# A change to a kernel

A Trainium2 kernel in Tile. Each change is traced through the code before it is run; then its result is given, and at the end why.

## The inputs

From the reference program:

~~~python
kernel_name = 'mk_hybrid_d2_jaxref_r4_2a8d07'
~~~

The reference program's inputs, by name, type and shape:

~~~text
L0_attn_a_x: float32 [2, 2048, 256]
L0_attn_a_W_in: float32 [256, 512]
L0_attn_a_W_xproj: float32 [256, 128]
L0_attn_a_W_dt: float32 [64, 256]
L0_attn_a_b_dt: float32 [256]
L0_attn_a_W_out: float32 [256, 256]
L0_attn_a_b_out: float32 [256]
L0_attn_a_W_res: float32 [256, 32]
L0_attn_a_A_log: float32 [16]
L0_attn_b_attn_W: float32 [256, 512]
L0_attn_b_attn_b: float32 [512]
L0_attn_b_freq_W: float32 [512, 64]
L0_attn_b_freq_b: float32 [64]
L0_attn_b_out_W: float32 [128, 256]
L0_attn_b_out_b: float32 [256]
L0_attn_b_proj_W: float32 [256, 256]
L0_attn_b_proj_b: float32 [256]
L0_attn_b_identity: float32 [256]
L0_ffn_slot_init: float32 [64, 256]
L0_ffn_w1: float32 [512, 128]
L0_ffn_b1: float32 [128]
L0_ffn_w2: float32 [128, 64]
L0_ffn_b2: float32 [64]
L0_ffn_tau: float32 [1]
L0_ffn_Wih: float32 [768, 256]
L0_ffn_Whh: float32 [768, 256]
L0_ffn_bih: float32 [768]
L0_ffn_bhh: float32 [768]
L0_ffn_wq: float32 [256, 64]
L0_ffn_bq: float32 [64]
L0_ffn_wk: float32 [256, 64]
L0_ffn_bk: float32 [64]
L0_ffn_wv: float32 [256, 256]
L0_ffn_bv: float32 [256]
L0_ffn_ln_g: float32 [256]
L0_ffn_ln_b: float32 [256]
L0_ffn_wvp: float32 [256, 256]
L0_ffn_bvp: float32 [256]
L0_ffn_wo: float32 [256, 256]
L0_ffn_bo: float32 [256]
L1_attn_a_W_in: float32 [1024, 256]
L1_attn_a_conv_w: float32 [512, 4]
L1_attn_a_conv_b: float32 [512]
L1_attn_a_k_ssm: float32 [512, 1024]
L1_attn_a_D_skip: float32 [512]
L1_attn_a_W_out: float32 [256, 512]
L1_attn_b_Wq: float32 [256, 256]
L1_attn_b_Wk: float32 [256, 256]
L1_attn_b_Wv: float32 [256, 256]
L1_attn_b_Wo: float32 [256, 256]
L1_ffn_W1: float32 [1024, 256]
L1_ffn_b1: float32 [1024]
L1_ffn_W2: float32 [256, 1024]
L1_ffn_b2: float32 [256]
~~~

## The kernel

This version passes the check below. Parts that the changes do not touch are left out, as marked.

~~~python
import math
from contextlib import ExitStack
import concourse.bass as bass
import concourse.tile as tile
from concourse import mybir
from concourse.bass import ds
from concourse.masks import make_causal_mask, make_identity
from concourse._compat import with_exitstack
F32 = mybir.dt.float32
AF = mybir.ActivationFunctionType
ALU = mybir.AluOpType
AX = mybir.AxisListType
PSUM = bass.MemoryType.PSUM
DRAM = bass.MemoryType.DRAM
P = 128
B, S, D = 2, 2048, 256
NT = B * S
NI = NT // P
NB = S // P
CH = 512
NCH = NT // CH
LN_EPS = 1e-5
N = 16
TS = 16
SUBS = 4
CSCALE = 2.0**30
SMALL = 1e-10
MAG_EPS = 1e-8
LN10 = math.log(10.0)
LOG_EXP = "natural_log_exp_and_others"
MAGIC = 12582912.0
TWO_PI_HI = 6.28125
TWO_PI_LO = 2.0 * math.pi - TWO_PI_HI
PI_BELOW = 3.1415925
L_CONV = 1024
TOEP = L_CONV + P
KREV = 1280
MASKED = -1e30
BF16 = mybir.dt.bfloat16
HALF = P // 2
GROUPS = 32
TG = 16
F32R = mybir.dt.float32r
def new(pool, shape, name, **kw):
    return pool.tile(list(shape), F32, name=name, tag=name, **kw)
class Kernel:
    def __init__(self, tc, ins):
        self.tc, self.nc, self.a = tc, tc.nc, ins
    def constants(self, pool):
        nc = self.nc
        self.ident = new(pool, [P, P], "ident")
        make_identity(nc, self.ident)
        self.ones1 = new(pool, [1, P], "ones1")
        nc.vector.memset(self.ones1, 1.0)
    def load(self, pool, name, shape=None, pat=None, eng=None, **kw):
        ap = self.a[name]
        if pat is not None:
            ap = ap.rearrange(pat, **kw)
        t = new(pool, shape or ap.shape, "w_" + name)
        (eng or self.nc.sync).dma_start(out=t, in_=ap)
        return t
    def load_row(self, pool, name):
        return self.load(pool, name, pat="(o n) -> o n", o=1)
    def load_cols(self, pool, name):
        n = self.a[name].shape[0]
        p = min(n, P)
        t = new(pool, [p, n // p], "w_" + name)
        with self.nc.allow_non_contiguous_dma(reason="a short vector"):
            self.nc.sync.dma_start(out=t, in_=self.a[name].rearrange("(k p) -> p k", p=p))
        return t
    def load_bcast(self, pool, name, parts=P):
        n = self.a[name].shape[0]
        t = new(pool, [parts, n], "w_" + name)
        self.nc.sync.dma_start(
            out=t, in_=self.a[name].rearrange("(o n) -> o n", o=1).to_broadcast([parts, n])
        )
        return t
    def rsqrt(self, pool, out, v, name):
        nc = self.nc
        y = new(pool, v.shape, name + "_y")
        nc.scalar.activation(y, v, AF.Sqrt)
        nc.vector.reciprocal(y, y)
        w = new(pool, v.shape, name + "_w")
        nc.vector.tensor_tensor(w, v, y, ALU.mult)
        nc.vector.tensor_tensor(w, w, y, ALU.mult)
        nc.vector.tensor_scalar(w, w, -0.5, 1.5, ALU.mult, ALU.add)
        nc.vector.tensor_tensor(out, y, w, ALU.mult)
    def norm_transpose(self, pool, psum, src, tiles, xT, xtok=None, lo=None):
        nc = self.nc
        G = min(8, len(tiles))
        for g0 in range(0, len(tiles), G):
            group = tiles[g0 : g0 + G]
            xs = [src(i) for i in group]
            mv = new(pool, [P, G, 2], "ln_mv")
            for j, x in enumerate(xs):
                st = new(pool, [P, 6], "ln_st")
                nc.vector.bn_stats(st, x)
                nc.vector.bn_aggr(mv[:, j, :], st)
            ve = new(pool, [P, G], "ln_ve")
            nc.vector.tensor_scalar(ve, mv[:, :, 1], LN_EPS, None, ALU.add)
            rs = new(pool, [P, G], "ln_rs")
            self.rsqrt(pool, rs, ve, "ln")
            for j0 in range(0, G, 2):
                ps = new(psum, [P, 2, 2, P], "ps_tr")
                for j in (j0, j0 + 1):
                    if xtok is None:
                        xn = new(pool, [P, D], "ln_xn")
                    else:
                        xn = xtok[:, group[j], 0:D]
                    nc.vector.tensor_scalar(
                        xn, xs[j], mv[:, j, 0:1], rs[:, j : j + 1], ALU.subtract, ALU.mult
                    )
                    for k in range(2):
                        nc.tensor.transpose(ps[:, j - j0, k, :], xn[:, k * P : (k + 1) * P], self.ident)
                c0 = (g0 + j0) * P
                turned = lambda t: t[:, :, c0 : c0 + 2 * P].rearrange("p k (j t) -> p j k t", j=2)
                if lo is None:
                    nc.scalar.copy(turned(xT), ps)
                else:
                    self.split(pool, ps, turned(xT), turned(lo))
    def add_to_x(self, i, ps):
        self.nc.vector.tensor_tensor(self.x[:, i, :], self.x[:, i, :], ps, ALU.add)
    def scan_tables(self, zs, dtd, dxd, tabd):
        tc, nc = self.tc, self.nc
        with ExitStack() as c:
            wp = c.enter_context(tc.tile_pool(name="sa_w", bufs=1))
            tp = c.enter_context(tc.tile_pool(name="sa_t", bufs=2))
            lp = c.enter_context(tc.tile_pool(name="sa_ln", bufs=3))
            xp = c.enter_context(tc.tile_pool(name="sa_x", bufs=16))
            pp = c.enter_context(tc.tile_pool(name="sa_ps", bufs=4, space=PSUM))
            pt = c.enter_context(tc.tile_pool(name="sa_pt", bufs=2, space=PSUM))
# ... lines 132 to 136 left out
            hp = c.enter_context(tc.tile_pool(name="sa_h", bufs=2))
# ... lines 138 to 141 left out
            def src(i):
                t = new(xp, [P, D], "sa_xi")
                nc.sync.dma_start(out=t, in_=self.a["x"][i * P : (i + 1) * P, :])
                return t
# ... lines 146 to 197 left out
        nc.scalar.activation(e, ps, AF.Abs, bias=bias)
# ... lines 199 to 207 left out
        acc = new(pool, sh, "sp_a")
# ... lines 209 to 213 left out
    def scan(self, y, dtd, dxd, tabd):
        tc, nc = self.tc, self.nc
        V, A, G = nc.vector, nc.scalar, nc.gpsimd
        J, TURN = 64, TG * GROUPS
        with ExitStack() as c:
            cp = c.enter_context(tc.tile_pool(name="sc_c", bufs=1))
            wp = c.enter_context(tc.tile_pool(name="sc_w", bufs=2))
            yp = c.enter_context(tc.tile_pool(name="sc_y", bufs=2))
            pp = c.enter_context(tc.tile_pool(name="sc_ps", bufs=1, space=PSUM))
            py = c.enter_context(tc.tile_pool(name="sc_py", bufs=2, space=PSUM))
            pa = c.enter_context(tc.tile_pool(name="sc_pa", bufs=1, space=PSUM))
# ... lines 225 to 304 left out
            def load(t0, j):
                tc_, ng, dx, cs = tg[j]
                for d, t in ((dtd, ng), (dxd, dx)):
                    for b in range(B):
                        ap = d[:, ds(t0 + b * S, TG), :].rearrange("r t j -> r (t j)")
                        nc.sync.dma_start(
                            out=t[b * 64 : (b + 1) * 64].rearrange("p t j -> p (t j)"),
                            in_=ap.unsqueeze(0).to_broadcast([16, 4, TG * J]),
                        )
            def rows(t0, j):
                A.copy(tg[j][0], tabs[:, :, ds(t0, TG)])
            def picked(j, k2):
                V.tensor_tensor(
                    tg[j][3][:, k2], tg[j][0][:, 2 + k2, :].unsqueeze(2).to_broadcast([P, TG, 8]),
                    pick.rearrange("p b r -> p (b r)").unsqueeze(1).to_broadcast([P, TG, 8]), ALU.mult,
                )
            def decay(j, s0, n, what):
                ng = tg[j][1][:, s0 : s0 + n]
                if what == 0:
                    A.activation(ng, ng, AF.Exp, scale=aneg)
                else:
                    A.activation(ng, ng, AF.Identity, scale=0.125, bias=-0.125)
            def drive(j, k, k2, o):
                A.activation(
                    bx[o][:, k2], tg[j][2][:, k], AF.Identity, scale=tg[j][0][:, k2, k : k + 1],
                    bias=0.0 if k2 else SMALL,
                )
            hc, hd = new(pp, [P, 2], "hc"), new(pp, [P, 2], "hd")
            w = lambda sh, name: new(wp, [P, *sh], name)
            wa = lambda name: new(pa, [P, J], name)
            def step(k, g, before, act_gap, dve_gap):
                tc_, ng, dx, cs = tg[g]
                ng = ng[:, k]
# ... lines 338 to 410 left out
                V.scalar_tensor_tensor(kd[o], kc, 0.5, dl, ALU.mult, ALU.add)
            def project(g, k, yps):
                for k2 in range(2):
                    nc.tensor.matmul(
                        yps[:, k, :], hist[g][:, k, k2], tg[g][3][:, k2, k], start=k2 == 0, stop=k2 == 1
                    )
            def outputs(t0, yps):
                ys = new(yp, [J, B, 4, TG], "ys")
                V.tensor_copy(ys, yps.rearrange("p t (b r) -> p b r t", b=B))
                for r in range(4):
                    nc.sync.dma_start(
                        out=yv[(r % 2) * J : (r % 2 + 1) * J, r // 2, :, ds(t0, TG)], in_=ys[:, :, r]
                    )
# ... lines 424 to 431 left out
            with tc.For_i(0, S, TURN) as iv:
                A.preload_act_table_set(LOG_EXP)
                with tc.manual_schedule():
                    late = None
                    for g in range(GROUPS):
# ... lines 437 to 439 left out
                        def act_gap(k):
                            for k2 in range(2):
                                if k + 1 < TG:
                                    drive(j, k + 1, k2, (k + 1) % 2)
                                else:
                                    drive(nxt, 0, k2, 0)
                            if k == 1:
                                rows(iv + (g + 1) * TG, nxt)
                            if 3 <= k < 11:
                                decay(nxt, (k - 3) // 2 * 4, 4, (k - 3) % 2)
                        def dve_gap(k):
                            if k == 1 and late is not None:
                                outputs(*late)
                            if k in (3, 4):
                                picked(nxt, k - 3)
                        for k in range(TG):
                            def before():
                                if k:
                                    project(j, k - 1, yps)
                                elif late is not None:
                                    project(1 - j, TG - 1, late[1])
# ... lines 461 to 464 left out
    def sublayer_a(self):
        tc, nc = self.tc, self.nc
        with ExitStack() as c:
            dp = c.enter_context(tc.tile_pool(name="a_dram", bufs=1, space=DRAM))
            kp = c.enter_context(tc.tile_pool(name="a_keep", bufs=1))
            tabd = dp.tile([96, NT], F32, name="tabd", tag="tabd")
            dtd = dp.tile([4, NT + TG, 64], F32, name="dtd", tag="dtd")
            dxd = dp.tile([4, NT + TG, 64], F32, name="dxd", tag="dxd")
# ... lines 473 to 480 left out
            pp = c.enter_context(tc.tile_pool(name="a_ps", bufs=4, space=PSUM))
# ... lines 482 to 489 left out
    def open_x(self):
        self.x = new(self.xpool(), [P, NI, D], "x")
    def load_x(self, src):
        xv = src.rearrange("(i p) d -> p i d", p=P)
        for i in range(0, NI, 4):
            self.nc.sync.dma_start(out=self.x[:, i : i + 4, :], in_=xv[:, i : i + 4, :])
    def router_weights(self, pool):
        tc, nc = self.tc, self.nc
        V, A = nc.vector, nc.scalar
# ... lines 499 to 516 left out
        with tc.tile_pool(name="rw_t", bufs=1) as tp, tc.tile_pool(name="rw_ps", bufs=1, space=PSUM) as pp:
# ... lines 518 to 553 left out
    def router(self):
        tc, nc = self.tc, self.nc
        V, A = nc.vector, nc.scalar
        w = self.r
        with ExitStack() as c:
            kp = c.enter_context(tc.tile_pool(name="r_k", bufs=1))
            lp = c.enter_context(tc.tile_pool(name="r_ln", bufs=3))
            tp = c.enter_context(tc.tile_pool(name="r_t", bufs=2))
            pt = c.enter_context(tc.tile_pool(name="r_pt", bufs=2, space=PSUM))
            pp = c.enter_context(tc.tile_pool(name="r_ps", bufs=3, space=PSUM))
            pa = c.enter_context(tc.tile_pool(name="r_pa", bufs=1, space=PSUM))
# ... lines 565 to 619 left out
            for b in range(B):
                rows = slice(b * 64, (b + 1) * 64)
                for i in range(NB):
# ... lines 623 to 626 left out
                    self.add_to_x(b * NB + i, ps[:, :D])
    def transposed(self, pool, pt, t, name):
        ps = new(pt, [P, 2, P], "ps_tr")
        for k in range(2):
            self.nc.tensor.transpose(ps[:, k, :], t[:, k * P : (k + 1) * P], self.ident)
        out = new(pool, [P, 2, P], name)
        self.nc.vector.tensor_copy(out, ps)
        return out
    def slots(self, tp, pp, pt, si_ps):
        nc = self.nc
        V, A = nc.vector, nc.scalar
        w = self.r
        slot = w["slot"]
        def product(lhs, rhs, n, bias=None, n0=0):
            ps = new(pp, [P, CH], "ps")
            o = ps[:, :n]
            if bias is not None:
                nc.tensor.matmul(o, self.ones1, bias, start=True, stop=False)
            for k in range(2):
                nc.tensor.matmul(
                    o, lhs[:, k, :], rhs[:, k, n0 : n0 + n], start=bias is None and k == 0, stop=k == 1
                )
            return o
# ... lines 650 to 690 left out
        ps = new(pt, [P, P], "ps_tr")
# ... lines 692 to 716 left out
    def bias_rows(self, pool, row, name, n):
        nc = self.nc
        V = nc.vector
        t = pool.tile([P, n], BF16, name=name, tag=name)
# ... lines 721 to 723 left out
        for k in range(3):
            piece = pool.tile([1, n], BF16, name=f"{name}_{k}", tag=f"{name}_{k}")
# ... lines 726 to 730 left out
    def sublayer_b(self):
        tc, nc = self.tc, self.nc
        V, A, G = nc.vector, nc.scalar, nc.gpsimd
        TURN, H = 1.0 / (2.0 * math.pi), 64
        with ExitStack() as c:
            kp = c.enter_context(tc.tile_pool(name="b_k", bufs=1))
# ... lines 737 to 740 left out
            ones_b = kp.tile([P, P], BF16, name="b_ones", tag="b_ones")
# ... lines 742 to 757 left out
            def before_first(k):
                n = 2**k
                G.tensor_copy(ab[k % 2][:H, :, 0:n], front[:H, 1:2].unsqueeze(2).to_broadcast([H, B, n]))
            def put(k, b, t, w, ps, move):
                n = 2**k
                wa = min(w, S - n - t)
                if wa > 0:
                    move(0, ab[k % 2][:H, b, t + n : t + n + wa], ps[:H, :wa])
                move(1, ab[k % 2][H:, b, t : t + w], ps[H:, :w])
            with ExitStack() as c2:
                lp = c2.enter_context(tc.tile_pool(name="b_ln", bufs=3))
                xp = c2.enter_context(tc.tile_pool(name="b_x", bufs=1))
                pt = c2.enter_context(tc.tile_pool(name="b_pt", bufs=2, space=PSUM))
                pp = c2.enter_context(tc.tile_pool(name="b_ps", bufs=4, space=PSUM))
# ... lines 772 to 785 left out
                def product(out, lhsT, rhs):
                    for k in range(2):
                        nc.tensor.matmul(out, lhsT(k), rhs(k), start=k == 0, stop=k == 1)
                def turned(w):
                    t = new(xp, [P, 2, P], "b_wT", bufs=2)
                    ps = new(pt, [P, 2, 2, P], "ps_tr")
                    for k in range(2):
                        nc.tensor.transpose(ps[:, 0, k, :], w[:, k * P : (k + 1) * P], self.ident)
                    A.copy(t, ps[:, 0])
                    return t
# ... lines 796 to 817 left out
                    def move(half, out, in_):
                        rows = slice(half * H, (half + 1) * H)
                        if half:
                            V.tensor_scalar(out, in_, front[rows, 0:1], None, ALU.add)
                        else:
                            A.activation(out, in_, AF.Identity, bias=front[rows, 0:1])
# ... lines 824 to 832 left out
            tp = c.enter_context(tc.tile_pool(name="b_t", bufs=3))
            yp = c.enter_context(tc.tile_pool(name="b_y", bufs=12))
            pf = c.enter_context(tc.tile_pool(name="b_pf", bufs=2, space=PSUM))
            pz = c.enter_context(tc.tile_pool(name="b_pz", bufs=4, space=PSUM))
            px = c.enter_context(tc.tile_pool(name="b_px", bufs=2, space=PSUM))
            c.enter_context(tc.manual_schedule(engines={mybir.EngineType.PE}))
            def phases(k, t0, b):
                f = new(pf, [P, CH], "ps_f")
                nc.tensor.matmul(f, total, ab[k % 2][:, b, t0 : t0 + CH], start=True, stop=True)
                return self.sine(tp, f, fb)
            def level(k, t0, b, sc):
                last, out = k == LEVELS - 1, []
                wide = D if last else 3 * P
                for j0 in range(0, 4, 2):
                    mx, zs = new(tp, [P, 2], "b_mx"), []
                    for j in (j0, j0 + 1):
# ... lines 849 to 853 left out
                        V.tensor_reduce(
                            mx[:, j - j0 : j - j0 + 1], z[:, 0:D], AX.X, ALU.max, apply_absolute_value=True
                        )
                        zs.append((b * NB + t0 // P + j, z))
                    V.tensor_scalar(mx, mx, 1e-6, None, ALU.add)
                    V.reciprocal(mx, mx)
                    for j, (i, z) in enumerate(zs):
                        if last:
                            y = new(yp, [P, D], "b_y")
                            V.scalar_tensor_tensor(y, z[:, 0:D], mx[:, j : j + 1], v[:, i, :], ALU.mult, ALU.mult)
                        else:
                            y = new(yp, [P, P], "b_abt")
                            A.activation(y, z[:, D:], AF.Copy, scale=mx[:, j : j + 1])
                        out.append(y)
                return out
            def turn_ab(k, t0, b, ys):
                for j0 in range(0, 4, 2):
                    ps = new(px, [P, D], "ps_x")
                    for j in range(2):
                        nc.tensor.transpose(ps[:, j * P : (j + 1) * P], ys[j0 + j], self.ident)
                    put(
                        k + 1, b, t0 + j0 * P, 2 * P, ps,
                        lambda half, out, in_: A.copy(out, in_) if half else V.tensor_copy(out, in_),
                    )
            def turn_y(y):
                ps = new(px, [P, D], "ps_x")
                for k in range(2):
                    nc.tensor.transpose(ps[:, k * P : (k + 1) * P], y[:, k * P : (k + 1) * P], self.ident)
                yT = new(yp, [P, 2, P], "b_yT")
                A.copy(yT.rearrange("p k t -> p (k t)"), ps)
                return yT
            def project(i, yT):
                ps = new(px, [P, D], "ps_x")
                for k in range(2):
                    nc.tensor.matmul(ps, yT[:, k], pw[:, k], start=k == 0, stop=False)
                nc.tensor.matmul(ps, ones_b, pb, start=False, stop=True)
                self.add_to_x(i, ps)
            LEVELS = S.bit_length() - 1
            todo = [(k, t0, b) for k in range(LEVELS) for t0 in range(S - CH, -1, -CH) for b in range(B)]
            ahead = [phases(*todo[0]), phases(*todo[1])]
            done, ready = None, []
            def turns():
                for args in ready:
                    project(*args)
                del ready[:]
                if done is not None:
                    (k, t0, b), ys = done
                    if k < LEVELS - 1:
                        turn_ab(k, t0, b, ys)
                    else:
                        ready.extend((b * NB + t0 // P + j, turn_y(y)) for j, y in enumerate(ys))
            for g, what in enumerate(todo):
                if what[1:] == (S - CH, 0) and what[0] < LEVELS - 1:
                    before_first(what[0] + 1)
                if g + 2 < len(todo):
                    ahead.append(phases(*todo[g + 2]))
                ys = level(*what, ahead[g])
                turns()
                done = what, ys
            turns()
            done = None
            turns()
    def sine(self, pool, f, bias):
        nc = self.nc
        V, A = nc.vector, nc.scalar
        u = new(pool, [P, CH], "sn_u")
        A.activation(u, f, AF.Identity, bias=bias)
        k = new(pool, [P, CH], "sn_k")
        V.tensor_scalar(k, u, MAGIC, None, ALU.add)
        V.scalar_tensor_tensor(u, k, MAGIC, u, ALU.subtract, ALU.subtract)
        A.activation(u, u, AF.Sin, scale=-2.0 * PI_BELOW)
        return u
    def sublayer_c(self):
        tc, nc = self.tc, self.nc
        V, A, G = nc.vector, nc.scalar, nc.gpsimd
        E, TAPS = 4, L_CONV // P
        Q = P // 4
        W = L_CONV + P + P - Q
        with ExitStack() as c:
            dp = c.enter_context(tc.tile_pool(name="c_dram", bufs=1, space=DRAM))
            yd = dp.tile([E * P, NB, B, P], F32, name="c_yd", tag="c_yd")
            xd = dp.tile([E * P, NT], F32, name="c_xd", tag="c_xd")
            kp = c.enter_context(tc.tile_pool(name="c_k", bufs=1))
            xT = new(kp, [P, 2, NT], "c_xT")
            wi = self.load(kp, "C_W_inT", pat="(k p) n -> p k n", p=P)
            wo = self.load(kp, "C_W_outT", pat="(k p) n -> p k n", p=P)
            cw = self.load(kp, "C_conv_w", pat="(k p) n -> p k n", p=P)
            cb = self.load_cols(kp, "C_conv_b")
            dk = self.load_cols(kp, "C_D_skip")
            xring = [new(kp, [P, P, TAPS + NB, B], f"c_x{j}") for j in range(2)]
            for t in xring:
                G.memset(t[:, :, 0:TAPS], 0.0)
            kb = c.enter_context(tc.tile_pool(name="c_kb", bufs=3))
            kr = self.a["C_krev"]
            def kernels(e, g):
                t = new(kb, [P, 4, W], "toep")
                for r in range(2):
                    first = kr.offset + (e * P + 4 * g + 2 * r) * KREV
                    (nc.scalar if r else nc.sync).dma_start(
                        out=t[r * (P - Q) : r * (P - Q) + Q, 2 * r : 2 * r + 2],
                        in_=bass.AP(kr.tensor, first, [[1, Q], [KREV, 2], [1, W]]),
                    )
                a, b = t[:, 0:2], t[:, 2:4]
                V.tensor_copy(a[Q : 2 * Q, :, 0 : W - Q], a[0:Q, :, Q:W])
                V.tensor_copy(a[2 * Q : P, :, 0 : W - 3 * Q], a[0 : 2 * Q, :, 2 * Q : W - Q])
                A.copy(b[2 * Q : 3 * Q, :, Q:W], b[3 * Q : P, :, 0 : W - Q])
                A.copy(b[0 : 2 * Q, :, 3 * Q : W], b[2 * Q : P, :, Q : W - 2 * Q])
                return t
            with tc.tile_pool(name="c_ln", bufs=2) as lp, tc.tile_pool(name="c_pl", bufs=2, space=PSUM) as pl:
                self.norm_transpose(lp, pl, lambda i: self.x[:, i, :], list(range(NI)), xT)
            tp = c.enter_context(tc.tile_pool(name="c_t", bufs=2))
            xp = c.enter_context(tc.tile_pool(name="c_xin", bufs=3))
            pp = c.enter_context(tc.tile_pool(name="c_ps", bufs=2, space=PSUM))
            pt = c.enter_context(tc.tile_pool(name="c_pt", bufs=1, space=PSUM))
            pc = c.enter_context(tc.tile_pool(name="c_pc", bufs=2, space=PSUM))
            po = c.enter_context(tc.tile_pool(name="c_po", bufs=1, space=PSUM))
            c.enter_context(tc.manual_schedule(engines={mybir.EngineType.PE}))
            last = [None]
            def produce(e, ch):
                b, i0, cs = ch // 4, ch % 4 * 4, slice(ch * CH, (ch + 1) * CH)
                ps = new(pp, [P, CH], "ps")
                for k in range(2):
                    nc.tensor.matmul(ps, wi[:, k, e * P : (e + 1) * P], xT[:, k, cs], start=k == 0, stop=k == 1)
                xin = new(xp, [P, 3 + CH], "c_xi")
                if i0 == 0:
                    V.memset(xin[:, 0:3], 0.0)
                else:
                    V.tensor_copy(xin[:, 0:3], last[0][:, CH : CH + 3])
                A.copy(xin[:, 3:], ps)
                last[0] = xin
                acc = new(tp, [P, CH], "c_acc")
                V.tensor_scalar(acc, xin[:, 0:CH], cw[:, e, 0:1], cb[:, e : e + 1], ALU.mult, ALU.add)
                for j in range(1, 4):
                    V.scalar_tensor_tensor(acc, xin[:, j : j + CH], cw[:, e, j : j + 1], acc, ALU.mult, ALU.add)
                xs = new(tp, [P, CH], "c_xs")
                A.activation(xs, acc, AF.Silu)
                G.dma_start(out=xd[e * P : (e + 1) * P, cs], in_=xs)
                return e, ch, xs
            def turn(e, ch, xs):
                b, i0 = ch // 4, ch % 4 * 4
                ps = new(pt, [P, 4, P], "ps_t")
                for j in range(4):
                    nc.tensor.transpose(ps[:, j, :], xs[:, j * P : (j + 1) * P], self.ident)
                V.tensor_copy(
                    xring[e % 2][:, :, TAPS + i0 : TAPS + i0 + 4, b], ps.rearrange("p j c -> p c j")
                )
            def convolve(e, g, t, ps):
                x = xring[e % 2]
                for m in range(TAPS + 1):
                    for j in range(4):
                        lo = L_CONV - m * P + j // 2 * (P - Q)
                        nc.tensor.matmul(
                            ps[j * 32 : (j + 1) * 32, g % 4, :],
                            x[:, 4 * g + j, TAPS - m : TAPS - m + NB, :].rearrange("p i b -> p (i b)"),
                            t[:, j, lo : lo + P], start=m == 0, stop=m == TAPS,
                        )
            def leave(e, g, ps):
                ys = new(tp, [P, 4, P], "c_ys")
                A.copy(ys, ps[:, :, ::-1])
                rows = slice(e * P + 4 * g, e * P + 4 * g + 16)
                A.dma_start(out=yd[rows].rearrange("(s j) i b t -> (j i b) s t", j=4), in_=ys)
            def finish(e, ch):
                b, i0, cs = ch // 4, ch % 4 * 4, slice(ch * CH, (ch + 1) * CH)
                yc, xs = new(tp, [P, CH], "c_yc"), new(tp, [P, CH], "c_xs")
                G.dma_start(out=yc.rearrange("p (i t) -> p i t", t=P), in_=yd[e * P : (e + 1) * P, i0 : i0 + 4, b])
                G.dma_start(out=xs, in_=xd[e * P : (e + 1) * P, cs])
                ps = new(pp, [P, CH], "ps")
                z0 = E * P + e * P
                for k in range(2):
                    nc.tensor.matmul(ps, wi[:, k, z0 : z0 + P], xT[:, k, cs], start=k == 0, stop=k == 1)
                sz = new(tp, [P, CH], "c_acc")
                A.activation(sz, ps, AF.Silu)
                V.scalar_tensor_tensor(yc, xs, dk[:, e : e + 1], yc, ALU.mult, ALU.add)
                V.tensor_tensor(yc, yc, sz, ALU.mult)
                return e, ch, yc
            def project(e, ch, yc):
                for j0 in range(0, 4, 2):
                    ps = new(po, [P, 2, D], "ps_o")
                    for j in (j0, j0 + 1):
                        nc.tensor.matmul(
                            ps[:, j - j0], yc[:, j * P : (j + 1) * P], wo[:, e, :], start=True, stop=True
                        )
                    i = ch * 4 + j0
                    V.tensor_tensor(self.x[:, i : i + 2, :], self.x[:, i : i + 2, :], ps, ALU.add)
            due = []
            def later(step, *todo):
                for f, args in due:
                    f(*args)
                due[:] = [(step, a) for a in todo]
            for ch in range(NCH):
                t = produce(0, ch)
                later(turn, t)
            later(turn)
            for e in range(E):
                for g in range(P // 4):
                    t = kernels(e, g)
                    if g % 4 == 0:
                        ps = new(pc, [P, 4, P], "ps_c")
                    convolve(e, g, t, ps)
                    if g % 4 == 3:
                        leave(e, g - 3, ps)
                    if g % 4 == 0:
                        work = []
                        if e + 1 < E:
                            work.append((turn, produce(e + 1, g // 4)))
                        if e > 0:
                            work.append((project, finish(e - 1, g // 4)))
                    elif g % 4 == 2:
                        for f, args in work:
                            f(*args)
            for ch in range(NCH):
                t = finish(E - 1, ch)
                later(project, t)
            later(project)
    def ternary_weights(self, pool):
        tc, nc = self.tc, self.nc
        V = nc.vector
        w = self.f = {}
        w["b1"] = self.load_cols(pool, "G_b1")
        w["ones"] = pool.tile([P, P], BF16, name="t_onesb", tag="t_onesb")
        V.memset(w["ones"], 1.0)
        with tc.tile_pool(name="t_t", bufs=1) as tp, tc.tile_pool(name="t_ps", bufs=1, space=PSUM) as pp:
            ones = new(tp, [P, P], "t_ones")
            V.memset(ones, 1.0)
            for n in ("W1T", "W2T"):
                t3 = self.load(tp, "G_" + n, pat="(k p) n -> p k n", p=P)
                w[n] = pool.tile(list(t3.shape), F32R, name="t_" + n, tag="t_" + n)
                t = t3.rearrange("p k n -> p (k n)")
                sm = new(tp, [P, 1], "t_sm")
                V.tensor_reduce(sm, t, AX.X, ALU.add, apply_absolute_value=True)
                ps = new(pp, [P, 1], "t_tot")
                nc.tensor.matmul(ps, ones, sm, start=True, stop=True)
                g = new(tp, [P, 1], "t_g")
                V.tensor_scalar(g, ps, 1.0 / (P * t.shape[1]), 1e-5, ALU.mult, ALU.add)
                V.reciprocal(g, g)
                V.tensor_scalar(t, t, g, MAGIC, ALU.mult, ALU.add)
                V.tensor_scalar(t, t, MAGIC, 1.0, ALU.subtract, ALU.min)
                V.tensor_scalar(w[n].rearrange("p k n -> p (k n)"), t, -1.0, None, ALU.max)
            w["b2"] = self.bias_rows(pool, self.load_row(tp, "G_b2"), "t_b2", D)
    def feed_forward(self, out=None):
        tc, nc = self.tc, self.nc
        V, A = nc.vector, nc.scalar
        w = self.f
        FF = 8
        r32 = lambda pool, shape, name: pool.tile(list(shape), F32R, name=name, tag=name)
        with ExitStack() as c:
            kp = c.enter_context(tc.tile_pool(name="f_k", bufs=1))
            lp = c.enter_context(tc.tile_pool(name="f_ln", bufs=3))
            tp = c.enter_context(tc.tile_pool(name="f_t", bufs=4))
            hp = c.enter_context(tc.tile_pool(name="f_h", bufs=2))
            pt = c.enter_context(tc.tile_pool(name="f_pt", bufs=2, space=PSUM))
            pp = c.enter_context(tc.tile_pool(name="f_ps", bufs=4, space=PSUM))
            po = c.enter_context(tc.tile_pool(name="f_po", bufs=2, space=PSUM))
            xT = [r32(kp, [P, 2, NT], f"f_xT{s}") for s in range(2)]
            self.norm_transpose(lp, pt, lambda i: self.x[:, i, :], list(range(NI)), xT[0], lo=xT[1])
            for ch in range(NCH):
                hT = [r32(hp, [P, FF, CH], f"f_hT{s}") for s in range(2)]
                for f in range(FF):
                    ps = new(pp, [P, CH], "ps")
                    for k in range(2):
                        for s in range(2):
                            nc.tensor.matmul(
                                ps, w["W1T"][:, k, f * P : (f + 1) * P], xT[s][:, k, ch * CH : (ch + 1) * CH],
                                start=k + s == 0, stop=k + s == 2,
                            )
# ... lines 1119 to 1121 left out
                for j in range(4):
                    i = ch * 4 + j
                    ps = new(po, [P, D], "ps_o")
                    for f in range(FF):
                        for s in range(2):
# ... lines 1127 to 1131 left out
                    self.add_to_x(i, ps)
                    if out is not None:
                        nc.sync.dma_start(out=out[i * P : (i + 1) * P, :], in_=self.x[:, i, :])
    def split(self, pool, x, hi, lo, eng=None):
        self.nc.scalar.copy(hi, x)
        (eng or self.nc.vector).tensor_tensor(lo, x, hi.bitcast(F32), ALU.subtract)
    def attention_inputs(self, qd, kd, vd):
        tc, nc = self.tc, self.nc
        V, A, G = nc.vector, nc.scalar, nc.gpsimd
        with ExitStack() as c:
            kp = c.enter_context(tc.tile_pool(name="di_k", bufs=1))
            lp = c.enter_context(tc.tile_pool(name="di_ln", bufs=2))
            hp = c.enter_context(tc.tile_pool(name="di_h", bufs=2))
            tp = c.enter_context(tc.tile_pool(name="di_t", bufs=2))
            pl = c.enter_context(tc.tile_pool(name="di_pl", bufs=2, space=PSUM))
            pq = c.enter_context(tc.tile_pool(name="di_pq", bufs=4, space=PSUM))
            pv = c.enter_context(tc.tile_pool(name="di_pv", bufs=2, space=PSUM))
# ... lines 1149 to 1169 left out
            for ch in range(NCH):
# ... lines 1171 to 1174 left out
                for dst, n in ((qd, "WqP"), (kd, "WkP")):
# ... lines 1176 to 1189 left out
                    halves = [tp.tile([P, 2, CH], F32R, name=f"d_half{j}", tag=f"d_half{j}") for j in range(2)]
# ... lines 1191 to 1204 left out
    def sublayer_d(self):
        tc, nc = self.tc, self.nc
        V, A, G = nc.vector, nc.scalar, nc.gpsimd
        HR, ROWS = 64, 66
        r32 = lambda pool, shape, name: pool.tile(list(shape), F32R, name=name, tag=name)
        with ExitStack() as c:
            dp = c.enter_context(tc.tile_pool(name="d_dram", bufs=1, space=DRAM))
            qd = dp.tile([B, 16, 2, 16, S], F32, name="d_qd", tag="d_qd")
            kd = dp.tile([B, 16, 2, 16, S], F32, name="d_kd", tag="d_kd")
            vd = dp.tile([NT, D], F32, name="d_vd", tag="d_vd")
            sd = dp.tile([32, 2, 4 * CH], F32, name="d_sd", tag="d_sd")
            kp = c.enter_context(tc.tile_pool(name="d_k", bufs=1))
# ... lines 1217 to 1227 left out
            KR, QR = 6, 3
# ... lines 1229 to 1237 left out
            qp = c.enter_context(tc.tile_pool(name="d_q", bufs=1))
# ... lines 1239 to 1241 left out
            tp = c.enter_context(tc.tile_pool(name="d_t", bufs=2))
            jp = c.enter_context(tc.tile_pool(name="d_j", bufs=1))
            op = c.enter_context(tc.tile_pool(name="d_o", bufs=3))
            sp = c.enter_context(tc.tile_pool(name="d_s", bufs=6))
            pm = c.enter_context(tc.tile_pool(name="d_pm", bufs=3, space=PSUM))
            pe = c.enter_context(tc.tile_pool(name="d_pe", bufs=3, space=PSUM))
            po = c.enter_context(tc.tile_pool(name="d_po", bufs=1, space=PSUM))
            px = c.enter_context(tc.tile_pool(name="d_px", bufs=1, space=PSUM))
            wo = self.load(kp, "D_WoP", pat="(k p) n -> p k n", p=P)
            def stack(t, src, b, g, blk, order):
                for r, half in enumerate(order):
                    nc.sync.dma_start(
                        out=t[r * 16 : (r + 1) * 16].bitcast(F32),
                        in_=src[b, g * 4 : g * 4 + 4, half, :, blk * CH : (blk + 1) * CH].rearrange("h c t -> c h t"),
                    )
# ... lines 1257 to 1307 left out
                def values(kt, q0, prs):
                    for hh in range(4):
                        nc.tensor.matmul(
                            o[hh * 32 : (hh + 1) * 32, q0:], ve[:, kt, hh, :], prs[hh][:, q0:],
                            start=kt == 0, stop=kt == nk - 1,
                        )
# ... lines 1314 to 1342 left out
            def normalize(unit, on):
                b, g, ch = unit[:3]
                rc = new(tp, [P, CH], "d_rc")
                ap = sd[(b * 4 + g) * 4 + ch, 1].rearrange("(h t) -> h t", h=4)
                for hh in range(4):
                    G.dma_start(
                        out=rc[hh * 32 : (hh + 1) * 32], in_=ap[hh : hh + 1].to_broadcast([32, CH])
                    )
                G.tensor_tensor(on, on, rc, ALU.mult)
            def project(unit, on):
                b, g, ch = unit[:3]
                for i0 in range(0, 4, 2):
                    ps = new(px, [P, CH], "ps_x")
                    for i in (i0, i0 + 1):
                        nc.tensor.matmul(
                            ps[:, (i - i0) * D : (i - i0 + 1) * D], on[:, i * P : (i + 1) * P], wo[:, g, :],
                            start=True, stop=True,
                        )
                    n = b * NB + ch * 4 + i0
                    V.tensor_tensor(
                        self.x[:, n : n + 2, :], self.x[:, n : n + 2, :],
                        ps.rearrange("p (i d) -> p i d", i=2), ALU.add,
                    )
# ... lines 1366 to 1379 left out
                def filler(share):
                    ready = total if share >= 0.85 else min(total - 1, math.ceil(total * share / 0.7))
                    while todo is not None and state[0] < ready:
                        next(todo)
                        state[0] += 1
# ... lines 1385 to 1395 left out
def kernel_body(ctx: ExitStack, tc: tile.TileContext, ins, out):
    k = Kernel(tc, ins)
    k.constants(ctx.enter_context(tc.tile_pool(name="const", bufs=1)))
    k.xpool = lambda: ctx.enter_context(tc.tile_pool(name="xpool", bufs=1, side="right"))
    k.sublayer_a()
    with tc.tile_pool(name="rw", bufs=1) as rw:
# ... lines 1402 to 1406 left out
    with tc.tile_pool(name="tw", bufs=1) as tw:
# ... lines 1408 to 1411 left out
def layouts(inputs):
# ... lines 1413 to 1415 left out
    A = "L0_attn_a_"
    o["A_W_in"] = a[A + "W_in"]
    xp = a[A + "W_xproj"]
# ... lines 1419 to 1427 left out
    o["A_h0"] = np.tile(h0.astype(np.float32)[:, None, :], (1, 4, 1)).reshape(128)
    F = "L0_ffn_"
# ... lines 1430 to 1437 left out
    C = "L1_attn_a_"
# ... lines 1439 to 1445 left out
    G = "L1_ffn_"
# ... lines 1447 to 1466 left out
    o["D_cos"], o["D_sin"] = np.tile(tc, (4, 1)), np.tile(ts, (4, 1))
    return {k: np.ascontiguousarray(v) for k, v in o.items()}
def kernel(**inputs):
# ... lines 1470 to 1472 left out
    arrays, args = {}, {}
    for name, a in layouts(inputs).items():
        arrays[f"in_{name}"] = a
        args[name] = nc.dram_tensor(f"in_{name}", a.shape, mybir.dt.from_np(a.dtype), kind="ExternalInput").ap()
    out = nc.dram_tensor("out_x", [NT, D], F32, kind="ExternalOutput").ap()
# ... lines 1478 to 1482 left out
~~~

## The check

Each version is built for the chip and then run in the instruction-level simulator with its race detector on. The run must end, and the outputs must be finite and agree with the reference within bounds. A version can fail by a data race, a semaphore race, a deadlock, NaN or inf, wrong values, a read of memory that it has not written, or a refusal by the build. The simulator fills memory that was never written with NaN and refuses most reads of bytes that still belong to an earlier tile. Tile gives a tile its slot at its first write; tiles of one tag take their slots in the order in which the code first writes them, while other ready work may be reordered; a deadlock over slots is found when the kernel is built.

## Change 1, to the kernel above

~~~diff
--- before.py
+++ after.py
@@ -945,20 +945,23 @@
                 G.memset(t[:, :, 0:TAPS], 0.0)
             kb = c.enter_context(tc.tile_pool(name="c_kb", bufs=3))
             kr = self.a["C_krev"]
-            def kernels(e, g):
-                t = new(kb, [P, 4, W], "toep")
+            toeps = {}
+            def load_toep(s):
+                e, g = s // 32, s % 32
+                t = toeps[s] = new(kb, [P, 4, W], "toep")
                 for r in range(2):
                     first = kr.offset + (e * P + 4 * g + 2 * r) * KREV
-                    (nc.scalar if r else nc.sync).dma_start(
+                    nc.sync.dma_start(
                         out=t[r * (P - Q) : r * (P - Q) + Q, 2 * r : 2 * r + 2],
                         in_=bass.AP(kr.tensor, first, [[1, Q], [KREV, 2], [1, W]]),
                     )
+            def fill_toep(s):
+                t = toeps[s]
                 a, b = t[:, 0:2], t[:, 2:4]
                 V.tensor_copy(a[Q : 2 * Q, :, 0 : W - Q], a[0:Q, :, Q:W])
+                A.copy(b[2 * Q : 3 * Q, :, Q:W], b[3 * Q : P, :, 0 : W - Q])
                 V.tensor_copy(a[2 * Q : P, :, 0 : W - 3 * Q], a[0 : 2 * Q, :, 2 * Q : W - Q])
-                A.copy(b[2 * Q : 3 * Q, :, Q:W], b[3 * Q : P, :, 0 : W - Q])
                 A.copy(b[0 : 2 * Q, :, 3 * Q : W], b[2 * Q : P, :, Q : W - 2 * Q])
-                return t
             with tc.tile_pool(name="c_ln", bufs=2) as lp, tc.tile_pool(name="c_pl", bufs=2, space=PSUM) as pl:
                 self.norm_transpose(lp, pl, lambda i: self.x[:, i, :], list(range(NI)), xT)
             tp = c.enter_context(tc.tile_pool(name="c_t", bufs=2))
@@ -966,39 +969,49 @@
             pp = c.enter_context(tc.tile_pool(name="c_ps", bufs=2, space=PSUM))
             pt = c.enter_context(tc.tile_pool(name="c_pt", bufs=1, space=PSUM))
             pc = c.enter_context(tc.tile_pool(name="c_pc", bufs=2, space=PSUM))
-            po = c.enter_context(tc.tile_pool(name="c_po", bufs=1, space=PSUM))
-            c.enter_context(tc.manual_schedule(engines={mybir.EngineType.PE}))
-            last = [None]
-            def produce(e, ch):
-                b, i0, cs = ch // 4, ch % 4 * 4, slice(ch * CH, (ch + 1) * CH)
-                ps = new(pp, [P, CH], "ps")
+            po = c.enter_context(tc.tile_pool(name="c_po", bufs=2, space=PSUM))
+            c.enter_context(tc.manual_schedule())
+            last, held = [None], {}
+            def x_project(e, ch):
+                ps = held["x"] = new(pp, [P, CH], "ps")
                 for k in range(2):
-                    nc.tensor.matmul(ps, wi[:, k, e * P : (e + 1) * P], xT[:, k, cs], start=k == 0, stop=k == 1)
-                xin = new(xp, [P, 3 + CH], "c_xi")
-                if i0 == 0:
+                    nc.tensor.matmul(
+                        ps, wi[:, k, e * P : (e + 1) * P], xT[:, k, ch * CH : (ch + 1) * CH],
+                        start=k == 0, stop=k == 1,
+                    )
+            def x_tap(e, j):
+                xin, acc = held["xin"], held["acc"]
+                V.scalar_tensor_tensor(acc, xin[:, j : j + CH], cw[:, e, j : j + 1], acc, ALU.mult, ALU.add)
+            def x_first(e, ch):
+                xin = held["xin"] = new(xp, [P, 3 + CH], "c_xi")
+                if ch % 4 == 0:
                     V.memset(xin[:, 0:3], 0.0)
                 else:
                     V.tensor_copy(xin[:, 0:3], last[0][:, CH : CH + 3])
-                A.copy(xin[:, 3:], ps)
+                A.copy(xin[:, 3:], held["x"])
                 last[0] = xin
-                acc = new(tp, [P, CH], "c_acc")
+                acc = held["acc"] = new(tp, [P, CH], "c_acc")
                 V.tensor_scalar(acc, xin[:, 0:CH], cw[:, e, 0:1], cb[:, e : e + 1], ALU.mult, ALU.add)
-                for j in range(1, 4):
-                    V.scalar_tensor_tensor(acc, xin[:, j : j + CH], cw[:, e, j : j + 1], acc, ALU.mult, ALU.add)
-                xs = new(tp, [P, CH], "c_xs")
-                A.activation(xs, acc, AF.Silu)
-                G.dma_start(out=xd[e * P : (e + 1) * P, cs], in_=xs)
-                return e, ch, xs
-            def turn(e, ch, xs):
+                x_tap(e, 1)
+            def x_rest(e):
+                x_tap(e, 2)
+                x_tap(e, 3)
+            def x_silu(e, ch):
+                xs = held["xs"] = new(tp, [P, CH], "c_xs")
+                A.activation(xs, held["acc"], AF.Silu)
+                G.dma_start(out=xd[e * P : (e + 1) * P, ch * CH : (ch + 1) * CH], in_=xs)
+            def x_turn():
+                ps = held["t"] = new(pt, [P, 4, P], "ps_t")
+                for j in range(4):
+                    nc.tensor.transpose(ps[:, j, :], held["xs"][:, j * P : (j + 1) * P], self.ident)
+            def x_keep(e, ch):
                 b, i0 = ch // 4, ch % 4 * 4
-                ps = new(pt, [P, 4, P], "ps_t")
-                for j in range(4):
-                    nc.tensor.transpose(ps[:, j, :], xs[:, j * P : (j + 1) * P], self.ident)
                 V.tensor_copy(
-                    xring[e % 2][:, :, TAPS + i0 : TAPS + i0 + 4, b], ps.rearrange("p j c -> p c j")
+                    xring[e % 2][:, :, TAPS + i0 : TAPS + i0 + 4, b], held["t"].rearrange("p j c -> p c j")
                 )
-            def convolve(e, g, t, ps):
-                x = xring[e % 2]
+            def convolve(s, ps):
+                e, g = s // 32, s % 32
+                x, t = xring[e % 2], toeps.pop(s)
                 for m in range(TAPS + 1):
                     for j in range(4):
                         lo = L_CONV - m * P + j // 2 * (P - Q)
@@ -1007,64 +1020,111 @@
                             x[:, 4 * g + j, TAPS - m : TAPS - m + NB, :].rearrange("p i b -> p (i b)"),
                             t[:, j, lo : lo + P], start=m == 0, stop=m == TAPS,
                         )
-            def leave(e, g, ps):
+            def leave(s, ps):
                 ys = new(tp, [P, 4, P], "c_ys")
                 A.copy(ys, ps[:, :, ::-1])
-                rows = slice(e * P + 4 * g, e * P + 4 * g + 16)
-                A.dma_start(out=yd[rows].rearrange("(s j) i b t -> (j i b) s t", j=4), in_=ys)
-            def finish(e, ch):
-                b, i0, cs = ch // 4, ch % 4 * 4, slice(ch * CH, (ch + 1) * CH)
-                yc, xs = new(tp, [P, CH], "c_yc"), new(tp, [P, CH], "c_xs")
+                G.dma_start(
+                    out=yd[4 * s : 4 * s + 16].rearrange("(s j) i b t -> (j i b) s t", j=4), in_=ys
+                )
+            def y_load(e, ch):
+                b, i0 = ch // 4, ch % 4 * 4
+                yc, xs = held["yc"], held["yx"] = new(tp, [P, CH], "c_yc"), new(tp, [P, CH], "c_xs")
                 G.dma_start(out=yc.rearrange("p (i t) -> p i t", t=P), in_=yd[e * P : (e + 1) * P, i0 : i0 + 4, b])
-                G.dma_start(out=xs, in_=xd[e * P : (e + 1) * P, cs])
-                ps = new(pp, [P, CH], "ps")
+                G.dma_start(out=xs, in_=xd[e * P : (e + 1) * P, ch * CH : (ch + 1) * CH])
+            def y_gate(e, ch):
+                ps = held["z"] = new(pp, [P, CH], "ps")
                 z0 = E * P + e * P
                 for k in range(2):
-                    nc.tensor.matmul(ps, wi[:, k, z0 : z0 + P], xT[:, k, cs], start=k == 0, stop=k == 1)
-                sz = new(tp, [P, CH], "c_acc")
-                A.activation(sz, ps, AF.Silu)
-                V.scalar_tensor_tensor(yc, xs, dk[:, e : e + 1], yc, ALU.mult, ALU.add)
-                V.tensor_tensor(yc, yc, sz, ALU.mult)
-                return e, ch, yc
-            def project(e, ch, yc):
+                    nc.tensor.matmul(
+                        ps, wi[:, k, z0 : z0 + P], xT[:, k, ch * CH : (ch + 1) * CH], start=k == 0, stop=k == 1
+                    )
+            def y_silu():
+                sz = held["sz"] = new(tp, [P, CH], "c_acc")
+                A.activation(sz, held["z"], AF.Silu)
+            def y_join(e):
+                yc = held["yc"]
+                V.scalar_tensor_tensor(yc, held["yx"], dk[:, e : e + 1], yc, ALU.mult, ALU.add)
+                V.tensor_tensor(yc, yc, held["sz"], ALU.mult)
+            def y_project(e):
+                yc = held["yc"]
+                held["o"] = []
                 for j0 in range(0, 4, 2):
                     ps = new(po, [P, 2, D], "ps_o")
                     for j in (j0, j0 + 1):
                         nc.tensor.matmul(
                             ps[:, j - j0], yc[:, j * P : (j + 1) * P], wo[:, e, :], start=True, stop=True
                         )
-                    i = ch * 4 + j0
+                    held["o"].append(ps)
+            def y_add(ch):
+                for j, ps in enumerate(held["o"]):
+                    i = ch * 4 + 2 * j
                     V.tensor_tensor(self.x[:, i : i + 2, :], self.x[:, i : i + 2, :], ps, ALU.add)
-            due = []
-            def later(step, *todo):
-                for f, args in due:
-                    f(*args)
-                due[:] = [(step, a) for a in todo]
+            load_toep(0)
+            load_toep(1)
+            x_project(0, 0)
             for ch in range(NCH):
-                t = produce(0, ch)
-                later(turn, t)
-            later(turn)
-            for e in range(E):
-                for g in range(P // 4):
-                    t = kernels(e, g)
-                    if g % 4 == 0:
-                        ps = new(pc, [P, 4, P], "ps_c")
-                    convolve(e, g, t, ps)
-                    if g % 4 == 3:
-                        leave(e, g - 3, ps)
-                    if g % 4 == 0:
-                        work = []
-                        if e + 1 < E:
-                            work.append((turn, produce(e + 1, g // 4)))
-                        if e > 0:
-                            work.append((project, finish(e - 1, g // 4)))
-                    elif g % 4 == 2:
-                        for f, args in work:
-                            f(*args)
+                x_first(0, ch)
+                if ch + 1 < NCH:
+                    x_project(0, ch + 1)
+                x_rest(0)
+                x_silu(0, ch)
+                x_turn()
+                x_keep(0, ch)
+            fill_toep(0)
+            out = None
+            for s in range(32 * E):
+                e, q, r = s // 32, s % 32 // 4, s % 4
+                more, done = e + 1 < E, e > 0
+                if s + 2 < 32 * E:
+                    load_toep(s + 2)
+                if r == 0:
+                    before, out = out, new(pc, [P, 4, P], "ps_c")
+                    if done:
+                        y_load(e - 1, q)
+                    if more:
+                        x_project(e + 1, q)
+                elif r == 1 and done:
+                    y_gate(e - 1, q)
+                elif r == 3:
+                    if more:
+                        x_turn()
+                    if done:
+                        y_project(e - 1)
+                if s + 1 < 32 * E:
+                    fill_toep(s + 1)
+                convolve(s, out)
+                if r == 0:
+                    if before is not None:
+                        leave(s - 4, before)
+                    if more:
+                        x_first(e + 1, q)
+                elif r == 1:
+                    if done:
+                        y_silu()
+                    if more:
+                        x_rest(e + 1)
+                elif r == 2:
+                    if more:
+                        x_silu(e + 1, q)
+                    if done:
+                        y_join(e - 1)
+                else:
+                    if more:
+                        x_keep(e + 1, q)
+                    if done:
+                        y_add(q)
+            leave(32 * E - 4, out)
+            y_load(E - 1, 0)
+            y_gate(E - 1, 0)
             for ch in range(NCH):
-                t = finish(E - 1, ch)
-                later(project, t)
-            later(project)
+                y_silu()
+                y_join(E - 1)
+                if ch + 1 < NCH:
+                    y_gate(E - 1, ch + 1)
+                y_project(E - 1)
+                if ch + 1 < NCH:
+                    y_load(E - 1, ch + 1)
+                y_add(ch)
     def ternary_weights(self, pool):
         tc, nc = self.tc, self.nc
         V = nc.vector
~~~

### Trace

1. The hunks, in order.
   - `kernels` becomes `load_toep(s)` and `fill_toep(s)`. Both toep loads go on `nc.sync`. Tag `toep` keeps 3 slots and tiles pass through the dict `toeps`. One V/A line is moved.
   - `c_po` goes from 1 to 2 buffers, and `manual_schedule()` covers all engines instead of PE only.
   - `produce` and `turn` are split into `x_project`, `x_first`, `x_rest`, `x_silu`, `x_turn` and `x_keep`, with tiles passed through `held`. Tags: `ps`, `c_xi`, `c_acc`, `c_xs`, `ps_t`.
   - `convolve` takes `s` and pops its toep tile.
   - `leave` takes `s`, and its DMA moves from A to G.
   - `finish` and `project` are split into `y_load`, `y_gate`, `y_silu`, `y_join`, `y_project` and `y_add`.
   - The driver loop is rewritten over s = 0..127. `leave` moves from step r = 3 to the next r = 0.

2. Toeplitz tiles. `load_toep(0)`, `load_toep(1)` and `fill_toep(0)` precede the loop. At s = 0 the code runs `load_toep(2)`, `fill_toep(1)`, `convolve(0)`. At s = 1 it runs `load_toep(3)`, which takes the slot of tile 0, whose last reader `convolve(0)` is already earlier in PE order. At s = 125 the last load is 127; at s = 126 the last fill is 127. Does the sync queue block a fill that its own release needs? The load of s+2 waits for convolve(s-1), which needs fill(s-1), issued two trips before. No cycle. The two engines write disjoint halves: `a, b = t[:, 0:2], t[:, 2:4]`, and each engine's two copies keep their mutual order, so the swapped line changes nothing.

3. PSUM space. `ps` has 2 banks (512 fp32 each), `ps_t` 1, `ps_c` 2, `ps_o` 2 (2 × 256 fp32): 7 of 8 banks. `c_pl` closes before these open. This fits.

4. `ps_c` slots. At s = 4, `before, out = out, new(...)`; `before` holds s = 0..3 and the new tile is first written in `convolve(4)`. Then `leave(0, before)` copies it. At s = 8 the third tile needs the first slot, released by the A copy issued at s = 4. Two slots suffice. The DMA rows `4 * s : 4 * s + 16` with s = 32e + g equal the old `e * P + 4 * g`.

5. The x chain. In the prologue, `x_first(0, ch)` consumes `held["x"]` before `x_project(0, ch + 1)` replaces it. In the main loop for s = 0..3, r = 0 runs `x_project(1, 0)` then `x_first`, r = 1 runs `x_rest`, r = 2 runs `x_silu`, r = 3 runs `x_turn` before `convolve` and `x_keep` after it. Each `held` name is written under that name before its read. `last[0]` is replaced only after the three-column copy from the earlier tile, and chunk 4 takes the memset.
   The ring `xring[(e+1) % 2]` is filled at q = 0..7 while `convolve` reads the other ring; its older reader, convolution of e - 1, is finished in PE order. At s = 31 the last `x_keep(1, 7)` precedes `convolve(32)` in code, so the dependence is tracked.

6. Slots of `c_acc` and `c_xs` (2 each) with both chains live, for example e = 1.
   - `c_acc`: x at r = 0, sz at r = 1. They are read last at r = 2, by `x_silu` and `y_join`. The next r = 0 reuses freed slots.
   - `c_xs`: `yx` at r = 0, last read in `y_join` at r = 2; `xs` at r = 2, last read by `x_turn` at r = 3 and the DMA to `xd`.
   - `c_yc`: r = 0 to `y_project` at r = 3, with 2 slots.
   - `ps`: x at r = 0 read by `x_first` at r = 0; z at r = 1 read by `y_silu` at r = 1.
   In every case the releasing reader is issued before the next taker on all queues, so the full manual order makes no slot cycle.

7. `ps_o`. `y_project` writes two tiles and `y_add` reads both afterwards. With 2 buffers the second tile can be written before the first is read. The pool change from 1 to 2 is what this needs, and it was made.

8. DRAM `yd`. Who writes the rows that `y_load` reads? At s = 32: e = 1, q = 0, r = 0, `done` is true. Order in code: `before, out = out, new(...)`, then `y_load(0, 0)`, then `x_project`, `fill_toep(33)`, `convolve(32)`, and only then `leave(s - 4, before)` = `leave(28, before)`.
   `y_load(0, 0)` reads `yd[0:128, 0:4, 0]`. `leave` calls issued before it: s arguments 0, 4, ..., 24, which cover rows 0..15 up to 96..111. `leave(28)` covers rows 112..127 and comes later in the program and on the same G queue. So 16 of the 128 rows are read before any write of them.

9. Can dependency tracking save this? The tracker orders accesses in the order the code makes them: the read comes first, so the later write waits on the read. The reordering goes the wrong way, and the G queue is in manual order anyway. In the replaced code, `leave` ran at g = 31, before `finish(e - 1, 0)` of the next e. The same inversion recurs at s = 64 (rows 240..255) and s = 96 (rows 368..383). For q = 1 onward, `leave(28)` has been issued, so those loads are ordered. The epilogue is right: `leave(32 * E - 4, out)` precedes `y_load(E - 1, 0)`.

10. What the bytes hold. `yd` is a DRAM tile written only by `leave`, so rows 112..127 have never been written as `yd`, and unwritten memory holds NaN in this simulator. They are bound for `yc` partitions 112..127. `y_join` computes `xs * dk + yc`, then multiplies by `sz`: a NaN there would stay NaN. `y_project` contracts over all 128 partitions, so such a NaN would make `ps_o` NaN in every column for tokens 0..511, and `y_add` would put it into `self.x`. On a chip, had the DRAM space been used earlier by the first sublayer's tiles, the bytes would be old data, giving wrong values; the pool's placement is not on the page.

11. Remaining places. The final loop: `y_join` for ch precedes `y_load(ch + 1)`, and `y_gate(ch + 1)` follows the `y_silu` that read the earlier z. `y_project` uses `held["yc"]` before it is replaced. `xd` rows for e - 1 are all written during e - 2 or the prologue. These hold.

12. Weighing: the build should succeed, with no slot cycle and enough banks. The one fault is certain on every schedule: `y_load(e - 1, 0)` is issued before the `leave` that writes its last 16 rows. The tracked order makes it a stale read rather than a race. The forecast is NaN, appearing first in `yc` at s = 32 and spreading to the output.

Verdict before the run: it produces NaN or inf (chance of passing: 3 in 100).

### Result

The version produced NaN or inf.

~~~text
NonfiniteError: c_yd_53713 has 8192 nan elements, 12.5%
~~~

## Trying a fix

Step 8 found this: `y_load(e - 1, q)` at s = 32 precedes `leave(28, before)`. The message's 8192 NaN elements of `c_yd` are rows 112..127 × 4 blocks × 128, 12.5% of the 65536 read. The repair must put that load after the `leave`.

~~~diff
--- before.py
+++ after.py
@@ -1080,6 +1080,4 @@
                 if r == 0:
                     before, out = out, new(pc, [P, 4, P], "ps_c")
-                    if done:
-                        y_load(e - 1, q)
                     if more:
                         x_project(e + 1, q)
@@ -1097,4 +1095,6 @@
                     if before is not None:
                         leave(s - 4, before)
+                    if done:
+                        y_load(e - 1, q)
                     if more:
                         x_first(e + 1, q)
~~~

At s = 32, 64 and 96 the last `leave` of the finished e is now issued before `y_load`, so the tracked dependence makes the load wait for those 16 rows. `held["yc"]` and `held["yx"]` are first read at r = 2, and no slot count changes. The load's new place adds no queue cycle. A pass is likely; the remaining risk is a race that the NaN hid under the full manual order. Chance of passing: 85 in 100.

The patched version passed the check.

The run confirms that the load order was the fault and that no race fault of the full manual order was hidden behind it; the patched version was not run on a chip. The patch cures the fault. It gives up the load's place ahead of the `leave` store on the G queue, at every q although only q = 0 needs it. The printed code shows no other load to mend.

## Why change 1 failed

The deciding rule is Tile's: dependences follow program order, so a read written ahead of its producer never waits for it. The old kernel was protected because `leave(e, g - 3, ps)` ran at `g % 4 == 3`, before the next `finish(e - 1, g // 4)`.

Not run: a chip would load whatever those DRAM bytes held, so its results could be wrong too.

The trace in hindsight. The forecast was right, by the real cause. Step 8 decided it, by listing the `leave` calls issued before `y_load(0, 0)`.

Step 12 is false in "appearing first in `yc`": the message finds the NaN in `c_yd`, the source of the load. Recounted and right: 7 banks (step 3), `leave(28)` (step 8), rows 240 to 255 and 368 to 383 (step 9).

The result leaves step 10's doubt about the DRAM pool's placement open: it shows that in the simulator the bytes held NaN. The pass of the patched version bears out the simulator side of steps 2 to 7 and 11.

To carry over. When a change moves a store or a load in program order, list the stores issued before each load that it may affect, at group boundaries too, and check that they cover all that the load needs.
